# A change to a kernel

A Trainium2 kernel in raw Bass. Each change is traced through the code before it is run; then its result is given, and at the end why.

## The inputs

The reference program's inputs, by name, type and shape:

~~~text
L0_attn_x: float32 [4, 2048, 256]
L0_attn_qkv_w: float32 [256, 768]
L0_attn_qkv_b: float32 [768]
L0_attn_out_w: float32 [256, 256]
L0_attn_out_b: float32 [256]
L0_ffn_gate_w: float32 [16, 256]
L0_ffn_gate_bias: float32 [16]
L0_ffn_w1: float32 [16, 192, 256]
L0_ffn_w2: float32 [16, 256, 192]
L0_ffn_w3: float32 [16, 192, 256]
L0_ffn_ws1: float32 [192, 256]
L0_ffn_ws2: float32 [256, 192]
L0_ffn_ws3: float32 [192, 256]
L0_c: float32 [4, 256]
L0_wmod: float32 [256, 1536]
~~~

## The kernel

This version passes the check below. Parts that the changes do not touch are left out, as marked.

~~~python
from contextlib import ExitStack
import numpy as np
import concourse.bass as bass
from concourse import mybir
F32 = mybir.dt.float32
I32 = mybir.dt.int32
U32 = mybir.dt.uint32
BF16 = mybir.dt.bfloat16
ALU = mybir.AluOpType
ACT = mybir.ActivationFunctionType
AX = mybir.AxisListType
B, T, D, H, HD = 4, 2048, 256, 16, 16
N = B * T
NT = N // 128
E, I, G = 16, 192, 4
IH = I // 2
NE = E + 1
TOPK = 4
PARTS = 2
FIRST = (0, 32)
TILES = (32, 32)
MT = max(TILES)
NI = tuple(n * TOPK + E - 1 for n in TILES)
BIG = 1e30
EPS = 1e-5
XT, PT_, NP, XI, XS, YG, RB, XQ = 3, 3, 5, 5, 6, 3, 8, 6
OWN = 5
STEPS = [(c, kt) for c in range(4) for kt in range(4 * c + 4)]
W_PARTS = ((0, 3), (3, 6), (6, 9), (9, 12), (12, 15), (15, NE))
ROUTE_SLOTS = 167
LOADS = [(z, 64 * odd + row, odd, k, n) for odd in (0, 1)
         for z, row, k, n in ((0, 0, 0, 2), (0, 32, 0, 2), (1, 0, 0, 1), (1, 16, 0, 1), (1, 32, 1, 1), (1, 48, 1, 1))]
LOADS += [(z, 64 - 64 * odd + row, odd, k, 1) for odd in (0, 1) for z, row, k in ((0, 0, 2), (0, 16, 0), (1, 0, 0), (1, 16, 2))]
NL = len(LOADS)
class Arena:
    def __init__(self, nc, at, end=None):
        self.nc, self.at, self.end = nc, at, end
    def __call__(self, name, shape, dt):
        size = (int(np.prod(shape[1:])) * (2 if dt == BF16 else 4) + 31) // 32 * 32
        assert self.end is None or self.at + size <= self.end, name
        t = self.nc.alloc_sbuf_tensor_at(name, shape, dt, offset=self.at)
        self.at += size
        return t
class Sems(dict):
    def __init__(self, nc, ctx):
        self.nc, self.ctx = nc, ctx
    def __missing__(self, name):
        self[name] = self.ctx.enter_context(self.nc.semaphore(name))
        return self[name]
class Once:
    def __init__(self, eng):
        self.eng, self.seen = eng, {}
    def wait_ge(self, sem, value):
        if self.seen.get(sem.num, 0) < value:
            self.eng.wait_ge(sem, value)
            self.seen[sem.num] = value
class Order:
    def __init__(self):
        self.items, self.nth = [], {}
    def __call__(self, name, *at):
        seen = self.nth.setdefault(name, {})
        seen[at] = len(seen) + 1
        self.items.append((name, *at))
    def n(self, name, *at):
        return self.nth[name][at]
    def has(self, name, *at):
        return at in self.nth.get(name, {})
class Units:
    def __init__(self):
        self.count, self.names, self.bank, self.before = 0, [], {}, {}
        self.banks = [1, 7]
    def __call__(self, *item):
        n = len(self.banks)
        self.bank[item] = self.banks[self.count % n]
        self.before[item] = self.names[self.count - n] if self.count >= n else None
        self.names.append(item)
        self.count += 1
def max_items(g):
    for j in (0, 2):
        for t in range(16):
            for kc in range(t // 4 + 1):
                yield ("max", g, j, t, kc)
                yield ("max", g, j + 1, t, kc)
        for k in (j, j + 1):
            yield ("neg", g, k)
            yield ("nturn", g, k)
def plan():
# ... lines 88 to 90 left out
    def unit(name, *at):
        if name in ("max", "nturn", "o_proj", "o_turn", "o_logits", "cnt"):
            u(name, *at)
        o(name, *at)
# ... lines 95 to 122 left out
    def fill(c):
        nonlocal filled
        if c >= 8:
            filled += 1
            while len(early) > total - total * filled // 96:
                unit(*early.pop(0))
# ... lines 129 to 153 left out
    o("lo", 15)
    while early:
        unit(*early.pop(0))
    o("attend")
    u.banks = [4, 5, 6]
    late = []
    def tick():
        for x in list(late):
            x[0] -= 1
            if x[0] <= 0:
                late.remove(x)
                for item in x[1]:
                    o(*item)
    def project(b):
        stages = ("o_load", "o_proj", "o_x1", "o_stat", "o_h2", "o_turn", "o_logits")
        for it in range(16 + len(stages) - 1):
            for d in reversed(range(len(stages))):
                if 0 <= it - d < 16:
                    while stages[d] == "o_proj" and not o.has("on", b, 3, (it - d) // 4):
                        yield
                    unit(stages[d], b, it - d)
                    yield
    def route(p):
        o("route0", p)
        while not o.has("o_logits", (FIRST[p] + TILES[p] - 1) // 16, 15):
            yield
        o("sge", p)
        for k in range(ROUTE_SLOTS):
            if k in (81, 82):
                unit("cnt", p, k - 81)
            o("route", p, k)
            yield
    def scatter(p):
        o("zero", p)
        yield
        o("hs", p, 0)
        o("hs", p, 1)
        for z in range(E):
            o("zpad", p, z)
            yield
        for t in range(TILES[p]):
            for j in range(TOPK):
                o("scat", p, t, j)
                yield
            if t + 2 < TILES[p]:
                o("hs", p, t + 2)
    def chain(*gens):
        for f in gens:
            yield from f
    def drain(f):
        for _ in f:
            pass
    def pumped(pumps):
        for x in pumps:
            x[1] += x[2]
            while x[1] >= 1:
                x[1] -= 1
                next(x[0], None)
    pend = []
    def values(g, i):
        c, kt = STEPS[i]
        o("pv", g, i)
        if kt == 4 * c + 3:
            o("oc", g // 4, g % 4, c)
            late.append([6, [("inv", g // 4, g % 4, c)]])
            late.append([10, [("on", g // 4, g % 4, c)]])
    part0 = chain(route(0), scatter(0))
    proj = [project(b) for b in range(4)]
    for part in range(NL):
        o("loadg", 1, part)
    for g in range(16):
        pumps = []
        if g % 4 == 0 and g > 0:
            pumps.append([proj[g // 4 - 1], 0.0, 4])
        if g % 4 == 3:
            pumps.append([proj[g // 4], -8.0, 2])
        if g >= 8:
            pumps.append([part0, 0.0, 0.7 if g == 12 else 1.7 if g > 12 else 1.4])
        mu = list(max_items(g + 1)) if g < 15 else []
        done = 0
        first = 11 if g == 0 else 0
        for i in range(40):
            want = min(len(mu), -(-len(mu) * max(0, i + 1 - first) // (38 - first)))
            def maxima(upto):
                nonlocal done
                while done < upto:
                    unit(*mu[done])
                    done += 1
            maxima((done + want) // 4 * 2)
            for j in range(4):
                o("st", g, i, j)
                if j % 2:
                    o("exp", g, i, j // 2)
            maxima(want)
            if len(pend) == 2:
                values(*pend.pop(0))
            pend.append((g, i))
            if i >= 2:
                pumped(pumps)
            tick()
            part = (i - 12 if g == 0 else i - 4)
            if g < 14 and 0 <= part < NL:
                o("loadg", g + 2, part)
            if i == 8 and g < 15:
                o("loadv", g + 1)
            if g == 15 and 9 <= i < 27 and i % 3 == 0:
                o("w13", (i - 9) // 3)
        if g % 4 == 0 and g > 0:
            drain(proj[g // 4 - 1])
    drain(part0)
    for n in range(2):
        o("jload", n)
    while pend:
        values(*pend.pop(0))
    o("w2")
    u.banks = [7]
    while late:
        tick()
    o("experts")
    def collect(p):
        o("yg", p, 0)
        o("yg", p, 1)
        for t in range(TILES[p]):
            if t + 2 < TILES[p]:
                o("yg", p, t + 2)
            yield
            while p > 0 and not o.has("fin", t):
                yield
            for j in range(TOPK):
                if j:
                    yield
                o("comb", p, t, j)
    jobs = [("x", 0, i) for i in range(NI[0])]
    jobs += [("x", 1, i) for i in range(NI[1])]
    jobs += [("s", i // 32, i) for i in range(NT)]
    def run(n0, n1, *pumps):
        pumps = [[f, 0.0, rate] for f, rate in pumps]
        for n in range(n0, min(n0 + XQ - 1, n1)):
            if not o.has("jload", n):
                o("jload", n)
        for m in range(n0, n1 + 3):
            for n in range(max(n0, m - 3), min(m, n1 - 1) + 1):
                if m - n == 0:
                    o("jin", n)
                    if jobs[n][0] == "s":
                        o("xload", n)
                    if n + XQ - 1 < n1:
                        o("jload", n + XQ - 1)
                elif m - n == 1:
                    o("jgate", n)
                elif m - n == 2:
                    o("jturn", n)
                else:
                    o("jdown", n)
                    if jobs[n][0] == "s":
                        o("fin", jobs[n][2])
            pumped(pumps)
        for f in pumps:
            drain(f[0])
    run(0, NI[0], (chain(proj[3], route(1), scatter(1)), 2.65))
    o("second")
    run(NI[0], sum(NI), (collect(0), 1))
    run(sum(NI), len(jobs), (collect(1), 2.3))
    return o, u, jobs
def program(nc, x, wqk, wv, bqk, bv, wo, ob, gw, gbias, w13, w2, cT, wmod, ropec, ropes, consts, fconst, out):
    def scratch(name, shape, dt=F32):
        return nc.dram_tensor(name, shape, dt, kind="Internal").ap()
    parts_d = scratch("qk_parts", [B, H, 2, 3, HD, T], BF16)
    v_d = scratch("v_rows", [B, 4, 128, T // 128, 68])
    x1_d = scratch("x1_rows", [N, D])
    h2_d = scratch("h2_rows", [N, D])
    mod_d = scratch("mod_rows", [4, B, D])
    rd_d = scratch("rden_rows", [64, 4, 512])
    xg_d = [scratch(f"x_slots{p}", [(NI[p] + 1 + E) * 128, D]) for p in range(PARTS)]
    y_d = [scratch(f"y_slots{p}", [NI[p] * 128, D]) for p in range(PARTS)]
    o, u, jobs = plan()
    with ExitStack() as ctx:
        s = Sems(nc, ctx)
        PB = ctx.enter_context(nc.psum_tensor("PB", [128, 8, 512], F32))
        A = Arena(nc, (int(nc.sbuf_base) + 31) // 32 * 32)
        ident = A("ident", [128, 128], F32)
        pick = A("pick", [128, 2, 128], BF16)
        tri = A("tri", [128, 2, 128], BF16)
        mhalf = A("mhalf", [128, 4], F32)
        mT = A("mT", [128, 4, 4], F32)
        obB = A("obB", [128, 256], F32)
        wo_s = A("wo_s", [128, 4, 256], F32)
        mx = A("mx", [128, 4, 16, 4], F32)
        nm = A("nm", [128, 4, 16], F32)
        nh = A("nh", [16, 2, 2, 128], BF16)
        nh_end = A.at
        L = A("L", [128, NT, 16], F32)
        sidu = A("sidu", [128, NT, 4], U32)
        wts = A("wts", [128, NT, 4], F32)
        tile_es = A("tile_es", [33, NI[0] + 1], I32)
        tile_e = [tile_es[32 * p:32 * p + 1, :] for p in range(PARTS)]
        gw_s = A("gw_s", [128, 2, 16], F32)
        gbB = A("gbB", [128, 16], F32)
        FC = MT + NI[0] + 1 + 1 + 2 * E
# ... lines 353 to 366 left out
        rsf = A("rsf", [128, 2], F32)
        Rsg, Rsb, Rrk, Rcm, Rsa = (A(f"R{n}", [128, MT, 16], F32) for n in ("sg", "sb", "rk", "cm", "sa"))
        Rselb = A("Rselb", [128, MT, 16], BF16)
        Rwsum = A("Rwsum", [128, MT], F32)
# ... lines 371 to 376 left out
        ON = A("ON", [128, 4, T], F32)
        qo_at = A.at
        QO = A("QO", [128, 3, 4, T], BF16)
        ko_at = A.at
        KO = A("KO", [128, 3, 4, T], BF16)
        v_at = A.at
        V = A("V", [128, 2, 16, 68], F32)
        P = A("P", [128, NP, 2, 512], F32)
# ... lines 385 to 388 left out
        def A_(name, shape, dt, pools=pools):
            size = (int(np.prod(shape[1:])) * (2 if dt == BF16 else 4) + 31) // 32 * 32
            pool = next(p for p in [*pools, *late_pools] if p.at + size <= p.end)
            return pool(name, shape, dt)
        pt = [A_(f"pt{w}", [128, 3, 4, 512], BF16, late_pools) for w in range(PT_)]
        vst = A_("vst", [128, 2, 4, 4, 68], F32, late_pools)
# ... lines 395 to 427 left out
        A.at = qo_at + w_end
        W2 = [A("W20", [IH, NE, 256], F32)]
        GB = A("GB", [128, 4, 256], F32)
        assert A.at <= ko_at
        A.at = ko_at + w_end + 5 * 256 * 4
        W2.append(A("W21", [IH, NE, 256], F32))
        assert A.at <= v_at
        A.at = v_at
# ... lines 436 to 443 left out
        A.at = on_at
# ... lines 445 to 449 left out
        xch = x.rearrange("(c t p) d -> c p t d", t=4, p=128)
        def nb(step):
            c, kt = STEPS[step]
            q0 = max(c * 512, kt * 128)
            return (c + 1) * 512 - q0, q0 - c * 512
        def diag(step):
            return STEPS[step][1] >= 4 * STEPS[step][0]
        def chunk(g, i):
            return 4 * g + STEPS[i][0]
        def pbuf(g, i, p):
            return (2 * (40 * g + i) + p) % NP
        def pbuf_before(g, i, p):
            k = 2 * (40 * g + i) + p - NP
            return None if k < 0 else (k // 2 // 40, k // 2 % 40)
        def cut(g, i, p):
            return o.n("cut", g, i, p)
# ... lines 466 to 537 left out
        def last_with(count, key):
            return count[key]
        freed = {}
        for item, before in u.before.items():
# ... lines 542 to 560 left out
        def max_n(g, j):
            return o.n("max", g, j, 15, 3)
        pv_last = {g: o.n("pv", g, 39) for g in range(16)}
        n_logits = o.nth["o_logits"]
        def t_x1(i):
            return s[f"w_x1{i % XI}"], rows_done["w_x1", i]
        def t_h2(i):
            return s[f"w_h2{i % 3}"], rows_done["w_h2", i]
        y_bank = {n: 6 if n < NI[0] or (n - NI[0]) % 2 == 0 else 7 for n in range(len(jobs))}
        y_free = {n: n if n <= NI[0] else n - 1 for n in range(1, len(jobs))}
        block = ctx.enter_context(nc.Block())
        @block.sync
        def _(sync):
# ... lines 574 to 576 left out
            def load_x(c):
                sync.dma_start(xt[:, c % XT], xch[c]).then_inc(s[f"l_x{c % XT}"], 16)
            def load_xi(b, t):
                i = 16 * b + t
                sync.dma_start(xin[:, i % XI], x[128 * i:128 * i + 128, :]).then_inc(s[f"l_xi{i % XI}"], 16)
            for name, *at in o.items:
# ... lines 583 to 616 left out
                elif name == "loadg":
                    g, part = at
                    b, h0, k3 = g // 4, 4 * (g % 4), (g + 2) % 3
                    if g == 0:
                        for c in (1, 2, 3):
                            q.wait_ge(s[f"w_p{c % PT_}"], w_done[c])
                    elif g > 2:
                        q.wait_ge(s["pv"], pv_last[g - 3])
                    z, row, odd, k, n = LOADS[part]
                    sync.dma_start((QO, KO)[z][row:row + 16 * n, k3, odd:4:2, :],
                                   parts_d[b, h0 + odd:h0 + 4:2, z, k:k + n].rearrange("h k d t -> (k d) h t")
                                   ).then_inc(s[f"l_g{k3}"], 16)
                elif name == "loadv":
                    (g,) = at
                    if g == 0:
                        q.wait_ge(s["w_v0"], 32)
                        q.wait_ge(s["w_v1"], 32)
                    elif g > 1:
                        q.wait_ge(s["pv"], pv_last[g - 2])
                    sync.dma_start(V[:, g % 2], v_d[g // 4, g % 4]).then_inc(s[f"l_v{g % 2}"], 16)
                elif name == "attend":
                    for w in range(PT_):
                        q.wait_ge(s[f"w_p{w}"], n_w[w])
                    for k in (0, 1):
                        q.wait_ge(s[f"w_v{k}"], 8 * 16)
                    q.wait_ge(s["w_mod"], 16)
                    for j in range(4):
                        q.wait_ge(s[f"w_nm{j}"], 32)
                    q.wait_ge(s["nl"], 4)
                    q.wait_ge(s["hT"], 32)
                    q.wait_ge(s["obB"], 1)
                    q.wait_ge(s["l_o"], 48)
                    q.wait_ge(s["l_v0"], 16)
                    q.wait_ge(s["vb"], 32)
                    for k in (0, 1):
                        sync.dma_start(KO[96:98, k, 0:4:2, :], KO[96:98, 2, 0:4:2, :]).then_inc(s["l_ones"], 16)
                        sync.dma_start(KO[32:64, k, 1:4:2, :], KO[32:64, 2, 1:4:2, :]).then_inc(s["l_ones"], 16)
                        sync.dma_start(QO[34:64, k, 1:4:2, :], QO[34:64, 2, 1:4:2, :]).then_inc(s["l_ones"], 16)
                    sync.dma_start(gw_s[:, :, :], gw.rearrange("(k p) n -> p k n", p=128)).then_inc(s["l_rt"], 16)
                    sync.dma_start(fc_s[:, :], fconst).then_inc(s["l_rt"], 16)
                    sync.dma_start(gbB[:, :], gbias.partition_broadcast(128)).then_inc(s["l_rt"], 16)
                elif name == "oc":
                    b, gi, c = at
                    k, n = (4 * (4 * b + gi) + c) % 2, 4 * (4 * b + gi) + c
                    q.wait_ge(s["oc"], n + 1)
                    if n >= 2:
                        q.wait_ge(s["rd"], n - 1)
                    sync.dma_start(d16[:, k, :], osb[16:113:32, k, :].rearrange("p (a f) -> p a f", f=16)).then_inc(s[f"l_d{k}"], 16)
                elif name == "inv":
                    b, gi, c = at
                    n = 4 * (4 * b + gi) + c
                    k = n % 2
                    q.wait_ge(s["rd"], n + 1)
                    sync.dma_start(rd_d[n].rearrange("j (a f) -> (j a) f", f=16), r16[:, k, :]).then_inc(s[f"w_rd{k}"], 16)
                    q.wait_ge(s[f"w_rd{k}"], 16 * (n // 2 + 1))
                    if n >= 2:
                        q.wait_ge(s["on"], n - 1)
                    for j in range(4):
                        sync.dma_start(rden[32 * j:32 * j + 32, k, :], rd_d[n, j].partition_broadcast(32)).then_inc(s[f"l_rd{k}"], 16)
                elif name == "o_load":
                    b, t = at
                    i = 16 * b + t
                    if t == 0:
                        if b:
                            q.wait_ge(s["xg"], 16 * b)
                            q.wait_ge(s["h2"], 16 * b)
                        sync.dma_start(gaB[:, :], mod_d[0, b].partition_broadcast(128)).then_inc(s["l_ga"], 16)
                        sync.dma_start(modB[:, :, :], mod_d[2:4, b].partition_broadcast(128)).then_inc(s["l_mb"], 16)
                    if i >= XI:
                        q.wait_ge(s["xn2"], i - XI + 1)
                        q.wait_ge(*t_x1(i - XI))
# ... lines 688 to 698 left out
                elif name == "zero":
                    (p,) = at
                    q.wait_ge(s["zr"], p + 1)
                    for z in range(TILES[p] * TOPK, NI[p] + 1):
                        sync.dma_start(xg_d[p][128 * z:128 * z + 128, :], zr).then_inc(s[f"w_t{p}"], 16)
                elif name == "hs":
# ... lines 705 to 716 left out
                elif name == "jload":
                    (n,) = at
                    kind, p, i = jobs[n]
                    q.wait_ge(s["pv"], pv_last[14 if n < 3 else 15])
                    if n >= XQ:
                        q.wait_ge(s["jt"], n - XQ + 1)
                    if kind == "s":
                        q.wait_ge(*t_h2(i))
                        sync.dma_start(xq[n % XQ], h2_d[128 * i:128 * i + 128, :]).then_inc(s[f"l_q{n % XQ}"], 16)
                    else:
                        for k in range(3):
                            q.wait_ge(s[f"w_s{p}{k}"], s_last[p, k])
                        sync.dma_start(xq[n % XQ], xg_d[p][128 * i:128 * i + 128, :]).then_inc(s[f"l_q{n % XQ}"], 16)
                elif name == "xload":
                    (n,) = at
                    kind, p, i = jobs[n]
                    if n - XS >= sum(NI):
                        q.wait_ge(s["fin"], o.n("fin", jobs[n - XS][2]))
                    q.wait_ge(s["pv"], pv_last[15])
# ... lines 736 to 743 left out
                elif name == "fin":
                    (i,) = at
                    n = sum(NI) + i
                    q.wait_ge(s["fin"], o.n("fin", i))
                    sync.dma_start(out[128 * i:128 * i + 128, :], yo[:, n % 2]).then_inc(y_last[n][0], 16)
# ... lines 749 to 754 left out
        def _(pe):
# ... lines 756 to 758 left out
            def expert(n):
                kind, p, i = jobs[n]
                if kind != "x":
                    return slice(E, E + 1)
                if (p, i) not in regs:
                    k = min(RB, NI[p] + 1 - i)
                    half = i // RB % 2 * RB
                    pe.load(pe_regs[half:half + k], tile_e[p][:, i:i + k])
                    for j in range(k):
                        regs[p, i + j] = pe.snap(pe_regs[half + j], min_val=0, max_val=E)
                return bass.ds(regs[p, i], 1)
            for name, *at in o.items:
                item = (name, *at)
                if name == "mod":
                    q.wait_ge(s["l_wm"], 16)
                    q.wait_ge(s["c_v"], 3)
                    for n, (kind, f) in enumerate([(k, f) for k in (0, 1) for f in (0, 1)]):
                        for k in (0, 1):
                            col = kind * 256 + f * 128
                            mm = pe.matmul(PB[:, 7, 4 * n:4 * n + 4], wm_s[:, k, col:col + 128], sc[:, k, :], start=k == 0, stop=k == 1)
                    mm.then_inc(s["m_mod"], 1)
                elif name == "turn":
# ... lines 781 to 785 left out
                    for i in range(4):
                        mm = pe.transpose(PB[:, 0, 128 * i:128 * i + 128], xn[:, c % 2, i, 128 * f:128 * f + 128], ident[:, :])
                    mm.then_inc(s["tp"], 1)
                elif name == "gates":
                    for n, kind in enumerate((2, 5, 3, 4)):
                        for k in (0, 1):
                            mm = pe.matmul(PB[0:4, 1 + 5 * (n // 2), 256 * (n % 2):256 * (n % 2) + 256], sc[:, k, :],
                                           wm_s[:, k, kind * 256:kind * 256 + 256], start=k == 0, stop=k == 1)
                    mm.then_inc(s["m_gate"], 1)
# ... lines 795 to 797 left out
                    for gi in range(4):
                        mm = pe.matmul(PB[:, 7, 256:512], bvB[:, gi, :], wo_s[:, gi, :], start=gi == 0, stop=gi == 3)
                    mm.then_inc(s["m_bv"], 1)
                elif name == "qk":
                    c, m, f = at
                    if f == 0:
                        q.wait_ge(s["hT"], 2 * c + 2)
                        q.wait_ge(s["l_w"], 80)
                        if c:
                            q.wait_ge(s["rot"], 4 * (c - 1) + 2 * (m // 2) + 2)
                    mm = pe.matmul(PB[:, 2 + m, :], wqk_s[:, f, 128 * m:128 * m + 128], hT[:, c % 2, f, :], start=f == 0, stop=f == 1)
                    if f == 1:
                        mm.then_inc(s["qk"], 1)
                elif name == "v":
                    c, i = at
                    if i % 2 == 0:
                        if 2 * c + i // 2:
                            q.wait_ge(s["vb"], 2 * c + i // 2)
                        else:
                            q.wait_ge(s["gate"], 8)
                    for f in (0, 1):
                        mm = pe.matmul(PB[:, 6, 256 * (i % 2):256 * (i % 2) + 256], hT[:, c % 2, f, 128 * i:128 * i + 128],
                                       wv_s[:, f, :], start=f == 0, stop=f == 1)
                    if i % 2:
                        mm.then_inc(s["v"], 1)
                elif name == "attend":
                    q.wait_ge(s["rot"], 64)
                    q.wait_ge(s["vb"], 32)
                    q.wait_ge(s["hT"], 32)
                    q.wait_ge(s["nl"], 4)
                    q.wait_ge(s["mx"], max_n(0, 3))
                    q.wait_ge(s["p0"], 1)
                elif name == "max":
                    g, j, t, kc = at
                    k3, n = (g + 2) % 3, min(512, 128 * (t + 1) - 512 * kc)
                    bank = u.bank[item]
                    q.wait_ge(s[f"l_g{k3}"], 16 * NL * (g // 3 + 1))
                    if item in freed:
                        q.wait_ge(*freed[item])
                    half = slice(64 * (j % 2), 64 * (j % 2) + 64)
                    mm = pe.matmul(PB[:, bank, 0:n], QO[half, k3, j, 128 * t:128 * t + 128], KO[half, k3, j, 512 * kc:512 * kc + n],
                                   start=True, stop=True)
                    if kc == t // 4:
                        pe.matmul(PB[:, bank, n - 128:n], pick[half, 0, :], tri[half, 0, :], start=False, stop=True, skip_group_check=True)
                        mm = pe.matmul(PB[:, bank, n - 64:n], pick[half, 1, :], tri[half, 1, 64:128], start=False, stop=True,
                                       skip_group_check=True)
                    mm.then_inc(s["max"], 1)
                elif name == "nturn":
                    g, j = at
                    q.wait_ge(s["nm"], o.n("neg", g, j))
                    q.wait_ge(*freed[item])
                    pe.transpose(PB[0:16, u.bank[item], 0:128], nm[:, j, :], ident[:, :]).then_inc(s["nturn"], 1)
                elif name == "st":
                    g, i, j = at
                    c, kt = STEPS[i]
                    k3, p = (g + 2) % 3, j // 2
                    n, c0 = nb(i)
                    q0 = 512 * c + c0
                    q.wait_ge(s[f"l_g{k3}"], 16 * NL * (g // 3 + 1))
                    q.wait_ge(s[f"w_nm{j}"], 32 * (g + 1))
                    if g:
                        q.wait_ge(s["l_ones"], 96)
                    if o.n("exp", g, i, p) > 2:
                        q.wait_ge(s["exp"], o.n("exp", g, i, p) - 2)
                    rows = slice(0, 128 if j % 2 else 98)
                    mm = pe.matmul(PB[:, j, 0:n], KO[rows, k3, j, 128 * kt:128 * kt + 128], QO[rows, k3, j, q0:q0 + n],
                                   start=True, stop=True)
                    if j % 2:
                        mm.then_inc(s["st"], 1)
                elif name == "pv":
                    g, i = at
                    c, kt = STEPS[i]
                    n, c0 = nb(i)
                    for p in (0, 1):
                        if diag(i):
                            q.wait_ge(s["cut"], cut(g, i, p))
                        else:
                            q.wait_ge(s["exp"], o.n("exp", g, i, p))
                    q.wait_ge(s[f"l_v{g % 2}"], 16 * (g // 2 + 1))
                    if kt == 0:
                        if chunk(g, i):
                            q.wait_ge(s["oc"], chunk(g, i))
                        q.wait_ge(s["p0"], 1)
                    for j in range(4):
                        mm = pe.matmul(PB[32 * j:32 * j + 17, 7, c0:512], V[:, g % 2, kt, 17 * j:17 * j + 17],
                                       P[:, pbuf(g, i, j // 2), j % 2, 0:n], start=kt == 0, stop=True, skip_group_check=True)
                    mm.then_inc(s["pv"], 1)
                elif name == "o_proj":
                    b, t = at
                    bank = u.bank[item]
                    q.wait_ge(s["on"], o.n("on", b, 3, t // 4))
                    if u.bank[item] == 7:
                        q.wait_ge(s["oc"], 64)
                    if item in freed:
                        q.wait_ge(*freed[item])
                    for gi in range(4):
                        mm = pe.matmul(PB[:, bank, 0:256], ON[:, gi, 128 * t:128 * t + 128], wo_s[:, gi, :], start=gi == 0, stop=gi == 3)
                    mm.then_inc(s["proj"], 1)
                elif name == "o_turn":
                    b, t = at
                    i, bank = 16 * b + t, u.bank[item]
                    q.wait_ge(s["h2"], i + 1)
# ... lines 900 to 902 left out
                    for f in (0, 1):
                        mm = pe.transpose(PB[:, bank, 128 * f:128 * f + 128], h2t[:, i % 3, 128 * f:128 * f + 128], ident[:, :])
                    mm.then_inc(s["o_turn"], 1)
                elif name == "o_logits":
# ... lines 907 to 913 left out
                    for f in (0, 1):
                        mm = pe.matmul(PB[:, bank, 0:16], lT[:, f, :], gw_s[:, f, :], start=f == 0, stop=f == 1)
                    mm.then_inc(s["logits"], 1)
                elif name == "cnt":
# ... lines 918 to 920 left out
                    q.wait_ge(*freed[item])
                    pe.matmul(PB[:, u.bank[item], 0:512], (onesb, utri)[m][:, :], Rselb[:, :, :].rearrange("p t e -> p (t e)"),
                              start=True, stop=True).then_inc(s["cnt"], 1)
                elif name == "jin":
                    (n,) = at
                    k = n % 2
                    q.wait_ge(s[f"l_q{n % XQ}"], 16 * (n // XQ + 1))
                    if n >= 2:
                        q.wait_ge(s["xT"], n - 1)
                    else:
                        q.wait_ge(s["exp"], 1280)
                    for f in (0, 1):
                        mm = pe.transpose(PB[:, k, 128 * f:128 * f + 128], xq[n % XQ][:, 128 * f:128 * f + 128], ident[:, :])
                    mm.then_inc(s["jt"], 1)
                elif name == "jgate":
# ... lines 936 to 942 left out
                    for f in (0, 1):
                        mm = pe.matmul(PB[:, 2 + k, 0:2 * I], xT[:, k, f, :], W13[f][:, expert(n), :], start=f == 0, stop=f == 1)
                    mm.then_inc(s["gu"], 1)
                elif name == "jturn":
# ... lines 947 to 949 left out
                    if n >= 2:
                        q.wait_ge(s["haT"], n - 1)
                    else:
                        q.wait_ge(s["mx"], o.n("max", 15, 3, 15, 3))
                        q.wait_ge(s["nl"], 64)
                        q.wait_ge(s["cnt_v"], 2)
                    for f in (0, 1):
                        mm = pe.transpose(PB[0:IH, 4 + k, 128 * f:128 * f + 128], ha[:, k, IH * f:IH * f + IH], ident[:, :])
                    mm.then_inc(s["ht"], 1)
                elif name == "jdown":
# ... lines 960 to 973 left out
        def _(dve):
# ... lines 975 to 993 left out
            step = [0]
            def route(p):
                T0, PT = FIRST[p], TILES[p]
                sg, sb, rk, cm, sa, selb = (t[:, 0:PT, :] for t in (Rsg, Rsb, Rrk, Rcm, Rsa, Rselb))
# ... lines 998 to 1004 left out
                def prev():
                    if step[0]:
                        q.wait_ge(s["rt"], step[0])
                def done(ins):
                    step[0] += 1
                    ins.then_inc(s["rt"], 1)
                def tt(out, a, b, op):
                    prev()
                    done(dve.tensor_tensor(out, a, b, op))
                def ts(out, a, s1, s2, op0, op1=None):
                    prev()
                    if op1 is None:
                        done(dve.tensor_scalar(out, a, s1, s2, op0))
                    else:
                        done(dve.tensor_scalar(out, a, s1, s2, op0, op1))
                def stt(out, a, scalar, b, op0, op1):
                    prev()
                    done(dve.scalar_tensor_tensor(out=out, in0=a, scalar=scalar, in1=b, op0=op0, op1=op1))
                def cp(out, a):
                    prev()
                    done(dve.tensor_copy(out, a))
                def fill(out, value):
                    prev()
                    done(dve.memset(out, value))
                def add_up(out, a):
                    prev()
                    done(dve.tensor_reduce(out, a, AX.X, ALU.add))
                def ranks(vals, rank, tmp, n):
                    for d in range(1, n):
                        tt(tmp[:, :, 0:n - d], vals[:, :, 0:n - d], vals[:, :, d:n], ALU.is_ge)
                        yield
                        tt(rank[:, :, d:n], rank[:, :, d:n], tmp[:, :, 0:n - d], ALU.add)
                        yield
                        stt(rank[:, :, 0:n - d], rank[:, :, 0:n - d], 1.0, tmp[:, :, 0:n - d], ALU.add, ALU.subtract)
                        yield
# ... lines 1040 to 1162 left out
            for name, *at in o.items:
# ... lines 1164 to 1209 left out
                elif name == "rot":
                    c, z, half = at
                    tok = (c % 4) * 512
                    C, S = rC[:, tok:tok + 512], rS[:, tok:tok + 512]
# ... lines 1214 to 1235 left out
                elif name == "neg":
                    g, j = at
                    q.wait_ge(s["mx"], max_n(g, j))
                    dve.tensor_reduce(nm[:, j, :], mx[:, j], AX.X, ALU.max, negate=True).then_inc(s["nm"], 1)
                elif name == "nturn":
                    g, j = at
                    bank, n = u.bank[item], o.n(*item)
                    q.wait_ge(s["nturn"], n)
                    if j > 1:
                        q.wait_ge(s[f"w_nm{j - 2}"], 32 * (g + 1))
                    elif g:
                        q.wait_ge(s[f"w_nm{j + 2}"], 32 * g)
                    dve.tensor_copy(nh[:, j % 2, 0, :], PB[0:16, bank, 0:128]).then_inc(s["nh"], 1)
                    q.wait_ge(s["nh"], n)
# ... lines 1250 to 1269 left out
                elif name == "o_proj":
                    b, t = at
                    i = 16 * b + t
                    q.wait_ge(s["proj"], i + 1)
                    if i >= 2:
                        q.wait_ge(s["x1"], i - 1)
# ... lines 1276 to 1307 left out
                elif name == "comb":
# ... lines 1309 to 1311 left out
                    if j == 0:
                        q.wait_ge(s["proj"], 64)
                        if p:
                            q.wait_ge(s["yo"], sum(NI) + t + 1)
                        dve.tensor_scalar(acc[:, t, :], yg[:, k, 0, :], wts[:, i, 0:1], None, ALU.mult).then_inc(s["cb"], 1)
                    else:
# ... lines 1318 to 1349 left out
        def _(act):
# ... lines 1351 to 1353 left out
            for name, *at in o.items:
# ... lines 1355 to 1364 left out
                elif name == "vb":
                    c, z = at
                    q.wait_ge(s["v"], 2 * c + z + 1)
                    q.wait_ge(s["c_p"], 1)
                    if c >= 2:
                        q.wait_ge(s[f"w_v{c % 2}"], 16 * (c // 2))
# ... lines 1371 to 1386 left out
                elif name == "attend":
# ... lines 1388 to 1393 left out
                    q.wait_ge(s["w_mod"], 16)
                elif name == "exp":
                    g, i, p = at
                    n, c0 = nb(i)
                    q.wait_ge(s["st"], o.n(*item))
                    before = pbuf_before(g, i, p)
                    if before is not None:
                        q.wait_ge(s["pv"], o.n("pv", *before))
                    act.activation(P[:, pbuf(g, i, p), :, 0:n], PB[:, 2 * p:2 * p + 2, 0:n], ACT.Exp, scale=0.25).then_inc(s["exp"], 1)
                elif name == "oc":
                    b, gi, c = at
                    n = 4 * (4 * b + gi) + c
                    q.wait_ge(s["pv"], o.n("pv", 4 * b + gi, STEPS.index((c, 4 * c + 3))))
                    if n >= 2:
                        q.wait_ge(s["on"], n - 1)
# ... lines 1409 to 1417 left out
                elif name == "sge":
                    (p,) = at
                    q.wait_ge(s["L"], FIRST[p] + TILES[p])
                    if p:
                        q.wait_ge(s["w_t0"], 16 * (NI[0] + 1 - TILES[0] * TOPK))
                        q.wait_ge(s["w_z0"], 16 * E)
                        for k in range(3):
                            q.wait_ge(s[f"w_s0{k}"], s_last[0, k])
                    act.activation(Rsg[:, 0:TILES[p], :], L[:, FIRST[p]:FIRST[p] + TILES[p], :], ACT.Exp, scale=-1.0).then_inc(s["sge"], 1)
                elif name == "w2":
                    q.wait_ge(s["exp"], 1280)
                    for lo, hi in ((0, 6), (6, 12), (12, NE)):
                        for f in (0, 1):
                            act.dma_start(W2[f][:, lo:hi], w2[IH * f:IH * f + IH, lo:hi]).then_inc(s["l_ew2"], 16)
                elif name == "jin":
                    (n,) = at
                    k = n % 2
                    q.wait_ge(s["jt"], n + 1)
                    if n >= 2:
                        q.wait_ge(s["gu"], n - 1)
                    act.activation(xT[:, k], PB[:, k, 0:256].rearrange("p (f q) -> p f q", f=2), ACT.Copy).then_inc(s["xT"], 1)
                elif name == "jgate":
                    (n,) = at
                    k = n % 2
                    q.wait_ge(s["gu"], n + 1)
                    if n >= 2:
                        q.wait_ge(s["ha"], n - 1)
                    else:
                        q.wait_ge(s["pv"], pv_last[15])
                    act.activation(sl[:, k], PB[:, 2 + k, 0:I], ACT.Silu).then_inc(s["sl"], 1)
                elif name == "jturn":
                    (n,) = at
                    k = n % 2
                    q.wait_ge(s["ht"], n + 1)
                    if n >= 2:
                        q.wait_ge(s["dn"], n - 1)
                    act.activation(haT[:, k], PB[0:IH, 4 + k, 0:256].rearrange("p (f q) -> p f q", f=2), ACT.Copy).then_inc(s["haT"], 1)
        @block.gpsimd
        def _(pool):
            q = Once(pool)
            pool.memset(vst[:, :, :, :, :], 1.0).then_inc(s["c_p"], 1)
            q.wait_ge(s["c_p"], 1)
            pool.memset(KO[96:98, 2, 0:4:2, :], 1.0).then_inc(s["c_p"], 1)
            pool.memset(QO[32:64, 2, 1:4:2, :], 0.0).then_inc(s["c_p"], 1)
            pool.memset(KO[32:64, 2, 1:4:2, :], 0.0).then_inc(s["c_p"], 1)
            q.wait_ge(s["c_p"], 4)
            pool.memset(KO[32:34, 2, 1:4:2, :], 1.0).then_inc(s["c_p"], 1)
            q.wait_ge(s["c_p"], 5)
            for name, *at in o.items:
                item = (name, *at)
                if name == "norm":
                    (c,) = at
                    z = c % 2
                    q.wait_ge(s["ln"], 9 * c + 9)
                    q.wait_ge(s["c_k"], 5)
                    pool.tensor_tensor(rstd[:, z, :], ve[:, z, :], mhalf[:, :], ALU.pow).then_inc(s["rs"], 1)
                elif name == "gates":
                    q.wait_ge(s["l_o"], 48)
                    pool.tensor_copy(bvB[:, :, :], bv_s[:, :].unsqueeze(2).broadcast_to([128, 4, 128])).then_inc(s["bvB"], 1)
                elif name == "rot":
                    c, z, half = at
                    q.wait_ge(s["rot"], 4 * c + 2 * z + half + 1)
                    if c >= 2:
                        q.wait_ge(s["p_rest"], c - 1)
                    pool.tensor_tensor(r[:, c % 2, 2 * z + half, :], ta[:, half], tb[:, half],
                                       (ALU.subtract, ALU.add)[half]).then_inc(s["rsum"], 1)
                elif name == "hi":
                    (c,) = at
                    q.wait_ge(s["p_hi"], c + 1)
                    q.wait_ge(s["rsum"], 4 * c + 4)
                    if c >= 2:
                        q.wait_ge(*lo_done[c - 2])
                    pool.tensor_tensor(pe_[:, c % 2], r[:, c % 2], pt[c % PT_][:, 0], ALU.subtract).then_inc(s["p_rest"], 1)
                elif name == "lo" and not (at[0] < OWN or at[0] > 13):
                    (c,) = at
                    w = c % PT_
                    q.wait_ge(s["p_mid"], c + 1)
                    pool.tensor_tensor(pt[w][:, 2], pe_[:, c % 2], pt[w][:, 1], ALU.subtract).then_inc(s["lo_g"], 1)
                elif name == "nturn":
                    g, j = at
                    k3 = (g + 2) % 3
                    q.wait_ge(s["nl"], o.n(*item))
                    q.wait_ge(s[f"l_g{k3}"], 16 * NL * (g // 3 + 1))
                    row = 32 if j % 2 else 96
                    for k in (0, 1):
                        pool.dma_start(QO[row + k:row + k + 1, k3, j, :].rearrange("o (t q) -> o t q", q=128),
                                       nh[:, j % 2, k, :]).then_inc(s[f"w_nm{j}"], 16)
                elif name == "attend":
                    q.wait_ge(s["rot"], 64)
# ... lines 1507 to 1513 left out
                elif name == "route0" and at[0] == 0:
                    pool.memset(onesb[:, :], 1.0).then_inc(s["utri"], 1)
                    q.wait_ge(s["utri"], 1)
                    pool.affine_select(out=utri[:, :], in_=onesb[:, :], compare_op=ALU.is_gt, fill=0.0, base=0, pattern=[[1, 128]],
                                       channel_multiplier=-1).then_inc(s["utri"], 1)
                elif name == "exp" and diag(at[1]):
                    g, i, p = at
                    k = pbuf(g, i, p)
                    q.wait_ge(s["exp"], o.n(*item))
                    pool.affine_select(out=P[:, k, :, 0:128], in_=P[:, k, :, 0:128], compare_op=ALU.is_ge, fill=0.0, base=0,
                                       pattern=[[0, 2], [1, 128]], channel_multiplier=-1).then_inc(s["cut"], 1)
                elif name == "on":
# ... lines 1526 to 1529 left out
                    if b:
                        q.wait_ge(s["proj"], o.n("o_proj", b - 1, 4 * c + 3))
                    pool.tensor_tensor(ON[:, gi, 512 * c:512 * c + 512], osb[:, n % 2], rden[:, n % 2], ALU.mult).then_inc(s["on"], 1)
                elif name == "o_x1":
                    b, t = at
                    i = 16 * b + t
                    q.wait_ge(s["xo"], i + 1)
                    q.wait_ge(s["l_ga"], 16 * (b + 1))
                    pool.tensor_tensor(xo[:, i % 2], xo[:, i % 2], gaB[:, :], ALU.mult).then_inc(s["xg"], 1)
                    q.wait_ge(s["xg"], i + 1)
                    q.wait_ge(s[f"l_xi{i % XI}"], rows_done["l_xi", i])
                    pool.tensor_tensor(xin[:, i % XI], xo[:, i % 2], xin[:, i % XI], ALU.add).then_inc(s["x1"], 1)
                elif name == "o_stat":
                    b, t = at
# ... lines 1544 to 1546 left out
                    if i >= 2:
                        q.wait_ge(s["xn2"], i - 1)
                    pool.tensor_tensor(rsf[:, k:k + 1], vef[:, k:k + 1], mhalf[:, 0:1], ALU.pow).then_inc(s["rs2"], 1)
                elif name == "o_h2":
                    b, t = at
                    i = 16 * b + t
                    q.wait_ge(s["xn2"], i + 1)
                    q.wait_ge(s["l_mb"], 16 * (b + 1))
                    pool.tensor_tensor(h2t[:, i % 3], h2t[:, i % 3], modB[:, 1], ALU.mult).then_inc(s["md2"], 1)
                    q.wait_ge(s["md2"], i + 1)
                    pool.tensor_tensor(h2t[:, i % 3], h2t[:, i % 3], modB[:, 0], ALU.add).then_inc(s["h2"], 1)
                elif name == "zero":
                    (p,) = at
                    q.wait_ge(s["routed"], p + 1)
                    pool.memset(zr, 0.0).then_inc(s["zr"], 1)
                elif name == "zpad":
                    p, z = at
                    q.wait_ge(s["zr"], p + 1)
                    q.wait_ge(s[f"w_t{p}"], 16 * (NI[p] + 1 - TILES[p] * TOPK))
                    pool.indirect_dma_start(xg_d[p][:, :], bass.IndirectOffsetOnAxis(zidu[:, p, z:z + 1], 0), zr,
                                            None).then_inc(s[f"w_z{p}"], 16)
# ... lines 1568 to 1587 left out
def tables():
# ... lines 1589 to 1603 left out
    return np.ascontiguousarray(np.tile(c, (16, 1))), np.ascontiguousarray(np.tile(s, (16, 1))), cons, fcon
def kernel(L0_attn_x, L0_attn_qkv_w, L0_attn_qkv_b, L0_attn_out_w, L0_attn_out_b, L0_ffn_gate_w, L0_ffn_gate_bias,
# ... lines 1606 to 1641 left out
    args = {n: nc.dram_tensor(f"in_{n}", v.shape, mybir.dt.from_np(v.dtype), kind="ExternalInput").ap()
            for n, v in arrays.items()}
    args["out"] = nc.dram_tensor("out_0", (N, D), F32, kind="ExternalOutput").ap()
# ... lines 1645 to 1648 left out
~~~

## The check

Each version is built for the chip and then run in the instruction-level simulator with its race detector on. The run must end, and the outputs must be finite and agree with the reference within bounds. A version can fail by a data race, a semaphore race, a deadlock, NaN or inf, wrong values, a read of memory that it has not written, or a refusal by the build. The simulator fills memory that was never written with NaN and refuses most reads of bytes that still belong to an earlier tile.

## Change 1, to the kernel above

~~~diff
--- before.py
+++ after.py
@@ -239,14 +239,14 @@
                 while done < upto:
                     unit(*mu[done])
                     done += 1
-            maxima((done + want) // 4 * 2)
-            for j in range(4):
-                o("st", g, i, j)
-                if j % 2:
-                    o("exp", g, i, j // 2)
-            maxima(want)
+            maxima((done + want + 2) // 4 * 2)
+            o("st", g, i, 0)
+            o("exp", g, i, 0)
             if len(pend) == 2:
                 values(*pend.pop(0))
+            maxima(want)
+            o("st", g, i, 1)
+            o("exp", g, i, 1)
             pend.append((g, i))
             if i >= 2:
                 pumped(pumps)
@@ -310,7 +310,10 @@
             pumped(pumps)
         for f in pumps:
             drain(f[0])
-    run(0, NI[0], (chain(proj[3], route(1), scatter(1)), 2.65))
+    def once(name, *at):
+        while not o.has(name, *at):
+            yield
+    run(0, NI[0], (chain(proj[3], route(1)), 4), (chain(once("route", 1, ROUTE_SLOTS - 1), scatter(1)), 1.8))
     o("second")
     run(NI[0], sum(NI), (collect(0), 1))
     run(sum(NI), len(jobs), (collect(1), 2.3))
@@ -650,8 +653,7 @@
                     q.wait_ge(s["vb"], 32)
                     for k in (0, 1):
                         sync.dma_start(KO[96:98, k, 0:4:2, :], KO[96:98, 2, 0:4:2, :]).then_inc(s["l_ones"], 16)
-                        sync.dma_start(KO[32:64, k, 1:4:2, :], KO[32:64, 2, 1:4:2, :]).then_inc(s["l_ones"], 16)
-                        sync.dma_start(QO[34:64, k, 1:4:2, :], QO[34:64, 2, 1:4:2, :]).then_inc(s["l_ones"], 16)
+                        sync.dma_start(KO[32:34, k, 1:4:2, :], KO[32:34, 2, 1:4:2, :]).then_inc(s["l_ones"], 16)
                     sync.dma_start(gw_s[:, :, :], gw.rearrange("(k p) n -> p k n", p=128)).then_inc(s["l_rt"], 16)
                     sync.dma_start(fc_s[:, :], fconst).then_inc(s["l_rt"], 16)
                     sync.dma_start(gbB[:, :], gbias.partition_broadcast(128)).then_inc(s["l_rt"], 16)
@@ -848,22 +850,25 @@
                     q.wait_ge(*freed[item])
                     pe.transpose(PB[0:16, u.bank[item], 0:128], nm[:, j, :], ident[:, :]).then_inc(s["nturn"], 1)
                 elif name == "st":
-                    g, i, j = at
+                    g, i, p = at
                     c, kt = STEPS[i]
-                    k3, p = (g + 2) % 3, j // 2
+                    k3 = (g + 2) % 3
                     n, c0 = nb(i)
                     q0 = 512 * c + c0
                     q.wait_ge(s[f"l_g{k3}"], 16 * NL * (g // 3 + 1))
-                    q.wait_ge(s[f"w_nm{j}"], 32 * (g + 1))
+                    for j in (2 * p, 2 * p + 1):
+                        q.wait_ge(s[f"w_nm{j}"], 32 * (g + 1))
                     if g:
-                        q.wait_ge(s["l_ones"], 96)
+                        q.wait_ge(s["l_ones"], 64)
                     if o.n("exp", g, i, p) > 2:
                         q.wait_ge(s["exp"], o.n("exp", g, i, p) - 2)
-                    rows = slice(0, 128 if j % 2 else 98)
-                    mm = pe.matmul(PB[:, j, 0:n], KO[rows, k3, j, 128 * kt:128 * kt + 128], QO[rows, k3, j, q0:q0 + n],
-                                   start=True, stop=True)
-                    if j % 2:
-                        mm.then_inc(s["st"], 1)
+                    for part in (0, 1):
+                        for j in (2 * p, 2 * p + 1):
+                            row = 64 * ((j + part) % 2)
+                            rows = slice(row, row + (34 if part else 64))
+                            mm = pe.matmul(PB[:, j, 0:n], KO[rows, k3, j, 128 * kt:128 * kt + 128], QO[rows, k3, j, q0:q0 + n],
+                                           start=part == 0, stop=part == 1)
+                    mm.then_inc(s["st"], 1)
                 elif name == "pv":
                     g, i = at
                     c, kt = STEPS[i]
@@ -1458,11 +1463,8 @@
             pool.memset(vst[:, :, :, :, :], 1.0).then_inc(s["c_p"], 1)
             q.wait_ge(s["c_p"], 1)
             pool.memset(KO[96:98, 2, 0:4:2, :], 1.0).then_inc(s["c_p"], 1)
-            pool.memset(QO[32:64, 2, 1:4:2, :], 0.0).then_inc(s["c_p"], 1)
-            pool.memset(KO[32:64, 2, 1:4:2, :], 0.0).then_inc(s["c_p"], 1)
-            q.wait_ge(s["c_p"], 4)
             pool.memset(KO[32:34, 2, 1:4:2, :], 1.0).then_inc(s["c_p"], 1)
-            q.wait_ge(s["c_p"], 5)
+            q.wait_ge(s["c_p"], 3)
             for name, *at in o.items:
                 item = (name, *at)
                 if name == "norm":
~~~

### Trace

1. The diff, hunk by hunk.
 - `plan()`, attention loop: the first `maxima` target gains `+ 2`. `st` becomes one item per head pair p instead of one per head j. `values` and the second `maxima` move between pair 0 and pair 1. This touches PSUM banks 0-7, the `P` slots, and semaphores `st`, `exp`, `pv`, `oc`.
 - `plan()`, first `run`: scatter(1) gets its own pump at 1.8, gated by a new generator `once`. proj[3] and route(1) run at 4.
 - sync `attend`: KO[32:64] shrinks to KO[32:34] and the QO[34:64] copy goes. This touches `l_ones`.
 - PE `st`: four matmuls per pair, split into a 64-row and a 34-row part. The `l_ones` wait becomes 64.
 - pool prologue: two zero memsets and a wait go. `c_p` now ends at 3.

2. `maxima((done + want + 2) // 4 * 2)`: can this run past `mu`? Each pair gives 2·(4·1+4·2+4·3+4·4)=80 max items plus 4 neg/nturn, so `len(mu)` = 84·2 = 168. At done = want = 168 the target is 338//4*2 = 168, so no overrun occurs. With done = want = 5 the target is 12//4*2 = 6, one above want; the loop then takes mu[5] early and the later `maxima(want)` does nothing. At g=0, i<11, want is 0 and the target is 2//4*2 = 0. For g=15 `mu` is empty and the target is 0. Indexing is safe.

3. Counts of `st` and `exp`. Each `("st", g, i, p)` ends with one `mm.then_inc(s["st"], 1)`, on the pair's last matmul. Each is followed in the list by `("exp", g, i, p)`. ACT waits `st` at `o.n(*item)`: for g=0, i=0 that is 1 then 2; for g=15, i=39 it is 1279 then 1280. The later waits `q.wait_ge(s["exp"], 1280)` still match 16·40·2. The matmuls complete in program order by the Trainium skill's TensorE page, so one increment on the fourth covers all four.

4. Slot and order check with the moved `values`. `pbuf_before` subtracts 5 from 2s+p, where s = 40g+i. For p=0 that gives 2s-5, step s-3. For p=1 it gives 2s-4, step s-2. Does exp(s,1) wait on a pv that comes behind its own st on the PE? pv(s-2) is now listed before st(s,1), and pv(s-3) was listed one trip earlier. pv(s-2) waits only `exp` or `cut` of step s-2 and, at kt==0, `oc` of the previous chunk, all earlier in the list. For s=2 the pv is (0,0), popped when `len(pend) == 2` first holds. No cycle arises here.

5. `oc` now sits on ACT between exp(s,0) and exp(s,1). It waits `on` >= n-1, that is on(n-2). `on` is emitted ten ticks after its `oc`. The tightest spacing between oc(n-2) and oc(n) is 4+8 = 12 steps (chunks 0 and 1 after the previous group's chunk 3), so on(n-2) is already in the list. pv's next kt==0 waits the same `oc` count as before. Closed.

6. PE waits of `st`. It takes both `w_nm` semaphores of the pair first: 32(g+1) each, from two pool DMAs of 16 per head. Those nturn items for g come in the loop of g-1 (want reaches 168 at i=37) or in the early phase for g=0. st(g,0,0) therefore waits on earlier items. The bank-reuse wait `o.n("exp", g, i, p) - 2` is exp of the same pair one step back, which read banks 2p and 2p+1. That covers both banks before any of the four writes.

7. Rows of the split contraction. Even heads by `LOADS`: main rows 0-63, extra rows 64-95, then KO ones at 96-97 against QO rows 96-97 from `nturn`. Odd heads: main 64-127, extra 0-31, ones and maxima at 32-33. With `row = 64 * ((j + part) % 2)`, j=0 reads 0:64 then 64:98, and j=1 reads 64:128 then 0:34. Every meaningful row is taken once, and the old zero rows 34-63 of odd heads drop out. The `max` items use `half`: 0-63 for even heads and 64-127 for odd ones. No printed reader of odd rows 34-63 remains, so removing their zeros leaves no unwritten read.

8. Accumulation flags. Bank 2p: start=True from j=2p part 0, then start=False for the same columns 0:n. Bank 2p+1 holds the other group. The Trainium skill's PSUM page makes `first_mm` clear only its own bank, so the two interleaved groups do not erase each other. Output M is 128 in all four, and n is the same in both parts. The sum of products equals the old one.

9. Row tiles. The two parts of one bank come from different row tiles: bank 2p from rows 0 then 64, bank 2p+1 from rows 64 then 0. The PSUM page warns that writes from different row tiles into one bank at the same time collide. Order is A(tile 0, bank 2p), B(tile 64, bank 2p+1), C(tile 64, bank 2p), D(tile 0, bank 2p+1). C shares its row tile with B, which follows A; D shares its tile with A and follows C. Adjacent concurrent pairs, A/B and C/D, use different banks. MATMULs start and end in program order, and C cannot stream through tile 64 before B has. B starts after A with the same n, so overlap between A and C is at most at the pipeline's edge. No semaphore separates them; whether the detector demands one is not shown. This remains a risk, not a finding.

10. Operand legality: 34 rows starting at partition 64 or 0 fit a 64-row tile, and starts at 64 are already used by `max`. The destination is one bank, n at most 512.

11. `l_ones`: k in (0,1), two DMAs of 16 each, so 64, matching the new wait. KO[32:34, 2] is the source.
 The pool's memsets of KO[96:98] and KO[32:34] touch disjoint rows, so no wait is needed between them. `c_p` runs 1, then +2 = 3, and `q.wait_ge(s["c_p"], 3)` covers both. The dropped wait for 4 protected the 32:34 write over the zeros, which no longer exist. `vb` waits only 1, which the first memset alone can give. sync reaches these rows after `w_nm` >= 32, whose pool DMAs are issued after the wait for 3, so the order holds. Other waits on `c_p` may lie in omitted lines; none printed asks for more than 3.

12. The pumps. `once("route", 1, 166)` yields until `o.has("route", 1, 166)`. `nth["route"]` is keyed by `(1, 166)`, so it matches. route(1) emits nothing after slot 166, so `zero` and `hs` of part 1 still follow all of it. Does it finish? `run` makes 146 trips. Pump 0 ends near trip 60, and scatter's roughly 145 yields at 1.8 need about 81 more. If not, `drain` takes pump 0 first, so `once` cannot spin for ever. Units go to bank 7 only, while `y_bank` is 6 for n < 143. Part-1 jobs are loaded only in the second run, after the drain, and wait on `w_s1*`.

13. Weighing. Counts, rows and order all close on printed lines. The riskiest new access is part 1's accumulation from another row tile into the same bank. It is closed, as far as the page goes, by the in-order MATMULs and the interleave `for part in (0, 1): for j in (2 * p, 2 * p + 1)`. A smaller risk is an omitted consumer of `c_p` or of `st` items. The forecast is a pass, with a bank conflict as the likeliest failure.

Verdict before the run: it passes the check (chance of passing: 80 in 100).

### Result

The version failed with a data race.

~~~text
PsumBankConflict: PSUM bank conflict (core 0): PE WRITE(PB) and the earlier PE WRITE(PB) both use PSUM bank 0, partitions 0-31, and nothing orders them: the earlier instruction is PE instruction #697 and engine PE is only synchronized with PE instructions through #696. PSUM collision: two Tensor Engine matmuls from different row tiles (stationary operands at SBUF partitions 0 and 64, tiling mode 64x128) write the same PSUM bank quadrant (partitions 0-127 and 0-127) without ordering. The PE array runs different row tiles of one tiling mode concurrently; on trn2 this is NRT error 1004 (PSUM_COLLISION) at 4 or more fp32 columns per matmul and silently wrong sums at 1-2 columns.
Prior Instruction I-4593 :  PE Matmult wait:S[w_nm1]>=32 out=[dt.float32@PB_set:[[4096, 128], [1, 512]]] in=[dt.bfloat16@QO_96_set+16384:[[24576, 64], [1, 512]], dt.bfloat16@KO_97_set+16384:[[24576, 64], [1, 128]]] start_tensor_calc=True stop_tensor_calc=False tile_size=(64, 128) tile_position=(0, 0) 
Current Instruction I-4595 :  PE Matmult out=[dt.float32@PB_set:[[4096, 128], [1, 512]]] in=[dt.bfloat16@QO_96_set+1589248:[[24576, 34], [1, 512]], dt.bfloat16@KO_97_set+1589248:[[24576, 34], [1, 128]]] start_tensor_calc=False stop_tensor_calc=True tile_size=(64, 128) tile_position=(64, 0) 
~~~

## Trying a fix

Step 9 named this pair and left it open: I-4593 is A, tile 0, PE instruction #697; I-4595 is C, 34 rows, tile 64. Both write bank 0, and PE is synchronized only through #696. Likewise B and D in bank 1: part 1 must wait for part 0's semaphore.

~~~diff
--- before.py
+++ after.py
@@ -864,4 +864,6 @@
                         q.wait_ge(s["exp"], o.n("exp", g, i, p) - 2)
                     for part in (0, 1):
+                        if part:
+                            q.wait_ge(s["st0"], o.n(*item))
                         for j in (2 * p, 2 * p + 1):
                             row = 64 * ((j + part) % 2)
@@ -869,5 +871,5 @@
                             mm = pe.matmul(PB[:, j, 0:n], KO[rows, k3, j, 128 * kt:128 * kt + 128], QO[rows, k3, j, q0:q0 + n],
                                            start=part == 0, stop=part == 1)
-                    mm.then_inc(s["st"], 1)
+                        mm.then_inc(s[("st0", "st")[part]], 1)
                 elif name == "pv":
                     g, i = at
~~~

B raises `st0` on completion; matmuls complete in order, so the wait before C covers A and B, hence both banks. Each item raises `st0` once and waits for its own ordinal, 1 to 1280, so nothing later on the queue is needed. `st` still rises once per item, after D. One more semaphore is used. A fault behind this one, in the moved `values` or the scatter pump, remains the larger risk. Chance of passing: 82 in 100.

The patched version passed the check.

The run confirms that the `st0` wait orders the two parts for the race detector; the patched version was not run on a chip. It cures the fault. C needs only A, and D only B; one count on B supplies both, so C also waits for B. The overlap between the parts is given up, while A/B and C/D may still overlap. The moved `values` and scatter pump passed along with it, untested alone.

## Why change 1 failed

The deciding rule is in the Trainium skill's PSUM page and in the message: different row tiles may not access one bank at once, and software must synchronize them. Queue order does not do so.

The original `st` used one matmul per bank, with rows from 0, so no second row tile wrote that bank within a group. On a chip the page's measured result for such overlapping writes is error 1004 at 4 or more columns, so harm is possible; whether A and C overlap at this spacing was not measured.

The trace in hindsight. Step 9 gave the warning, then played it down: "overlap between A and C is at most at the pipeline's edge". It took in-order MATMULs, with B in between, to keep A and C apart. The order of starts and ends does not make one end before the next starts: the TensorE page that step 3 names shows matmuls on different row tiles running together, about 4 ns apart, and one matmul's drain overlapping the next one's fill. That B has streamed through tile 64 therefore does not show that A has finished; a completion does, A's own or B's, and the patched version waits for B's. Even an edge overlap would break the rule.

"whether the detector demands one is not shown" left a stated hazard open, and step 13 then wrongly held it closed by "the in-order MATMULs and the interleave". Step 3's single increment orders ACT after the group, but nothing inside it. Step 8's separate-bank argument about flags is correct but does not address this collision. Step 4's "waits only" leaves out the `l_v` and `p0` waits that the printed `pv` branch also has; neither bears on this failure. The `c_p` and `l_ones` edits stay in the patched version.

To carry over. When matmuls at different row-tile positions of one tiling mode write one PSUM bank and quadrant, accumulating or not, look for a semaphore wait or an explicit drain that shows the earlier one complete before the later one starts; issue order, or another matmul placed between them, does not supply it.
